# A change to a kernel

A Trainium2 kernel in Tile for eight cores. Each change is traced through the code before it is run; then its result is given, and at the end why.

## The inputs

From the reference program:

~~~python
kernel_name = 'mk_conv_preact_d1_conv_nchw256_8b64b0'
def setup_float32(seed: int = 0):
    np.random.seed(seed)
    _w = jnp.asarray
    def _rec_inputs():
        import jax
        import jax.numpy as jnp
        _gk = jax.random.key(0)
        x = 7.22e-05 + 1 * jax.random.normal(jax.random.fold_in(_gk, 1), (32, 256, 32, 32), jnp.float32)
        return x
    x = _rec_inputs()
    def _L0_conv_setup():
        import jax, jax.numpy as jnp
        import numpy as np
        N_HEADS = 8
        EMBED_C = 256
        OUT_C = 256
        MASK_CENTER = True
        def _to_multihead(t):
            B, C, S = t.shape
            return jnp.transpose(t.reshape(B, N_HEADS, C // N_HEADS, S), (0, 1, 3, 2))
        key = jax.random.key(0)
        ks = jax.random.split(key, 5)
        B, C, H, W = (32, 256, 32, 32)
        x = jax.random.normal(ks[0], (B, C, H, W), dtype=jnp.float32)
        s = 1.0 / np.sqrt(C)
        q_w = jax.random.normal(ks[1], (EMBED_C, C), dtype=jnp.float32) * s
        q_b = jax.random.normal(ks[2], (EMBED_C,), dtype=jnp.float32) * s
        kv_w = jax.random.normal(ks[3], (EMBED_C + OUT_C, C), dtype=jnp.float32) * s
        kv_b = jax.random.normal(ks[4], (EMBED_C + OUT_C,), dtype=jnp.float32) * s
        return {'x': x, 'q_w': q_w, 'q_b': q_b, 'kv_w': kv_w, 'kv_b': kv_b}
    _L0_conv_all = _L0_conv_setup()
    _L0_conv_in = {k: v for k, v in _L0_conv_all.items() if k in ('q_w', 'q_b', 'kv_w', 'kv_b', )}
    del _L0_conv_all
    return {
        "x": x,
        "L0_conv_q_w": _L0_conv_in["q_w"],
        "L0_conv_q_b": _L0_conv_in["q_b"],
        "L0_conv_kv_w": _L0_conv_in["kv_w"],
        "L0_conv_kv_b": _L0_conv_in["kv_b"],
    }
def setup_inputs():
    return {k: jnp.asarray(v).astype(jnp.bfloat16) for k, v in setup_float32(0).items()}
~~~

## The kernel

This version passes the check below.

~~~python
import concourse.bass as bass
import concourse.tile as tile
from concourse import mybir
BF = mybir.dt.bfloat16
F32 = mybir.dt.float32
ALU = mybir.AluOpType
ACTF = mybir.ActivationFunctionType
def input_shard_spec():
    return {"x": (("core_a", "core_b", "hbm"), None, None, None)}
def kernel(tc, ins, outs):
    nc = tc.nc
    x = ins["x"]
    out = outs[0]
    NI = x.shape[0]
    S = 1024
    CH = 256
    NC = S // CH
    xv = x[:, :, :, :].rearrange("b (t p) h w -> b p t (h w)", p=128)
    ov = out[:, :, :, :].rearrange("(r b) (t p) h w -> b t p r (h w)", b=NI, p=128)
    scale = 1.0 / float(32.0) ** 0.5
    DHI = 2.0**60
    from contextlib import ExitStack
    with ExitStack() as es:
        cpool = es.enter_context(tc.sbuf_pool(name="const", bufs=1))
        rpool = es.enter_context(tc.sbuf_pool(name="recv", bufs=1))
        xpool = es.enter_context(tc.sbuf_pool(name="x", bufs=1))
        qkv = es.enter_context(tc.sbuf_pool(name="qkv", bufs=2))
        ppool = es.enter_context(tc.sbuf_pool(name="p", bufs=7))
        wk = es.enter_context(tc.sbuf_pool(name="wk", bufs=2))
        sps = es.enter_context(tc.psum_pool(name="sps", bufs=3))
        ops = es.enter_context(tc.psum_pool(name="ops", bufs=2))
        recv = [[rpool.tile([128, 8, S], BF, name=f"rv{b}_{t}") for t in range(2)] for b in range(NI)]
        okall = rpool.tile([128, 8, 2], BF, name="okall")
        ecc = ExitStack()
        cc = ecc.enter_context(
            tc.collective(
                replica_groups=[list(range(8))],
                shared_outs=[recv[b][t][:] for b in range(NI) for t in range(2)] + [okall[:]],
                sems=4 * NI + 3,
            )
        )
        xt = []
        for b in range(NI):
            xt.append(xpool.tile([128, 2, S], BF, name=f"x{b}"))
        nc.sync.dma_start(out=xt[0][:, 0, :], in_=xv[0][:, 0, :])
        nc.scalar.dma_start(out=xt[0][:, 1, :], in_=xv[0][:, 1, :])
        wq = ppool.tile([128, 2, 256], BF, name="wq", tag="pt")
        nc.sync.dma_start(out=wq[:], in_=ins["L0_conv_q_w"][:, :].rearrange("(t p) c -> p t c", p=128))
        wkv = ppool.tile([128, 4, 256], BF, name="wkv", tag="pt")
        nc.sync.dma_start(out=wkv[:], in_=ins["L0_conv_kv_w"][:, :].rearrange("(t p) c -> p t c", p=128))
        bqk = cpool.tile([128, 4], BF, name="bqk")
        nc.sync.dma_start(out=bqk[:, 0:2], in_=ins["L0_conv_q_b"][:].rearrange("(t p) -> p t", p=128))
        nc.sync.dma_start(out=bqk[:, 2:4], in_=ins["L0_conv_kv_b"][0:256].rearrange("(t p) -> p t", p=128))
        bv1 = cpool.tile([1, 256], BF, name="bv1")
        nc.sync.dma_start(out=bv1[:], in_=ins["L0_conv_kv_b"][256:512].rearrange("(o c) -> o c", o=1))
        for b in range(1, NI):
            nc.sync.dma_start(out=xt[b][:], in_=xv[b])
        E = mybir.EngineType
        es.enter_context(tc.manual_schedule(engines={E.PE, E.DVE, E.Activation, E.Pool}))
        ones = cpool.tile([128, 128], BF, name="ones")
        nc.vector.memset(ones[:], 1.0)
        wact = cpool.tile([128, 1], F32, name="wact")
        nc.scalar.activation(wact[:], ones[:, 0:1], ACTF.Exp)
        ident = cpool.tile([128, 128], BF, name="ident")
        nc.gpsimd.affine_select(out=ident[:], in_=ones[:, :128], pattern=[[-1, 128]], compare_op=ALU.is_equal,
                                fill=0.0, base=0, channel_multiplier=1)
        gmat = cpool.tile([128, 128], F32, name="gmat")
        nc.vector.memset(gmat[:], 0.125)
        nc.gpsimd.affine_select(out=gmat[:], in_=gmat[:], pattern=[[-8, 16], [0, 8]], compare_op=ALU.is_ge,
                                fill=0.0, base=0, channel_multiplier=1)
        nc.gpsimd.affine_select(out=gmat[:], in_=gmat[:], pattern=[[8, 16], [0, 8]], compare_op=ALU.is_ge,
                                fill=0.0, base=7, channel_multiplier=-1)
        dsum = cpool.tile([128, 256], F32, name="dsum")
        nc.gpsimd.memset(dsum[:], 0.0)
        ext = cpool.tile([128, 4], F32, name="ext")
        okm = cpool.tile([128, 2], BF, name="okm")
        okc = cpool.tile([128, 1], F32, name="okc")
        bad = cpool.tile([1, 1], mybir.dt.int32, name="bad")
        neghalf = cpool.tile([128, 2], F32, name="neghalf")
        nc.vector.memset(neghalf[:], -0.5)
        wT = cpool.tile([128, 2, 768], BF, name="wT")
        for ct in range(2):
            tp = sps.tile([128, 768], BF, name="tp", tag="S")
            for o in range(6):
                src = wq[:, o, ct * 128 : ct * 128 + 128] if o < 2 else wkv[:, o - 2, ct * 128 : ct * 128 + 128]
                nc.tensor.transpose(tp[:, o * 128 : o * 128 + 128], src, ident[:])
            nc.scalar.copy(wT[:, ct, :], tp[:])
        bvb = cpool.tile([128, 256], BF, name="bvb")
        bp = sps.tile([128, 256], F32, name="bp", tag="S")
        nc.tensor.matmul(bp[:], lhsT=ones[0:1, 0:128], rhs=bv1[:], start=True, stop=True)
        nc.scalar.copy(bvb[:], bp[:])
        nrow = cpool.tile([1, 128], BF, name="nrow")
        dsel = cpool.tile([128, 2 * NC, 32], BF, name="dsel")
        rsel = cpool.tile([128, 2 * NC, 4, 32], BF, name="rsel")
        nu = cpool.tile([128, 5], F32, name="nu")
        def late_consts():
            nc.vector.memset(nrow[:], 1.0)
            nc.vector.memset(nrow[:].rearrange("p (h f) -> p h f", h=4)[:, :, 2 * NC - 2 : 2 * NC], 0.0)
            rs = rsel[:].rearrange("p k h f -> p f k h")[:, 0]
            for i in range(2):
                nc.vector.tensor_reduce(nu[:, i : i + 1], rs[:, 4 * i : 4 * i + 4], op=ALU.add, axis=mybir.AxisListType.XY)
            nc.vector.tensor_reduce(nu[:, 2:3], rs[:, 0:1], op=ALU.add, axis=mybir.AxisListType.XY)
            for i in (3, 4):
                nc.vector.tensor_reduce(nu[:, i : i + 1], rs[:, 2 * i - 2 : 2 * i], op=ALU.add, axis=mybir.AxisListType.XY)
            for i in (0, 1, 3, 4):
                nc.vector.tensor_scalar(nu[:, i : i + 1], nu[:, i : i + 1], -1.0, 1.0, ALU.mult, ALU.add)
        st_img = {}
        def norm_parts(b, xcuts=((0, 512), (512, 1024))):
            D = {"done": set()}
            st_img[b] = D
            def alloc():
                D["stats"] = wk.tile([128, 2, 2, 6], F32, name="stats")
                D["mv"] = wk.tile([128, 2, 2], F32, name="mv")
                D["q"] = [qkv.tile([128, S], BF, name=f"q{t}") for t in range(2)]
                D["k"] = [qkv.tile([128, S], BF, name=f"k{t}") for t in range(2)]
                D["v"] = qkv.tile([128, 8, 256], BF, name="v")
            def st(t, k):
                def f():
                    if t == 0 and k == 0:
                        alloc()
                    nc.vector.bn_stats(D["stats"][:, t, k, :], xt[b][:, t, k * 512 : k * 512 + 512])
                    if k == 1:
                        nc.vector.bn_aggr(D["mv"][:, t, :], D["stats"][:, t, :, :])
                return f
            def chain_a():
                mv = D["mv"]
                sq = wk.tile([128, 2], F32, name="sq")
                nc.vector.tensor_tensor(sq[:], mv[:, :, 0], mv[:, :, 0], ALU.mult)
                nc.vector.scalar_tensor_tensor(mv[:, :, 1], mv[:, :, 1], 1e-5, sq[:], ALU.add, ALU.add)
            def chain_b():
                mv = D["mv"]
                gp = aux()
                nc.tensor.matmul(gp[:, 0:4], lhsT=gmat[:], rhs=mv[:].rearrange("p a b -> p (a b)"), start=True, stop=True)
                gs = wk.tile([128, 2, 2], F32, name="gs")
                D["gs"] = gs
                nc.vector.tensor_copy(gs[:].rearrange("p a b -> p (a b)"), gp[:, 0:4])
                sq2 = wk.tile([128, 2], F32, name="sq2")
                nc.vector.tensor_tensor(sq2[:], gs[:, :, 0], gs[:, :, 0], ALU.mult)
                var = wk.tile([128, 2], F32, name="var")
                nc.vector.tensor_tensor(var[:], gs[:, :, 1], sq2[:], ALU.subtract)
                nc.vector.tensor_scalar(var[:], var[:], 1e-5, None, ALU.max)
                rstd = wk.tile([128, 2], F32, name="rstd")
                D["rstd"] = rstd
                nc.gpsimd.tensor_tensor(rstd[:], var[:], neghalf[:], ALU.pow)
            def xn(lo, hi):
                def f():
                    if lo == 0:
                        D["nmr"] = wk.tile([128, 2], F32, name="nmr")
                        nc.vector.scalar_tensor_tensor(D["nmr"][:], D["gs"][:, :, 0], -1.0, D["rstd"][:], ALU.mult, ALU.mult)
                        D["xn"] = qkv.tile([128, 2, S], BF, name="xn", bufs=1)
                    sl = slice(lo, hi)
                    for t in range(2):
                        nc.vector.tensor_scalar(D["xn"][:, t, sl], xt[b][:, t, sl], D["rstd"][:, t : t + 1],
                                                D["nmr"][:, t : t + 1], ALU.mult, ALU.add)
                return f
            return [st(0, 0), st(0, 1), st(1, 0), st(1, 1), chain_a, chain_b] + [xn(lo, hi) for lo, hi in xcuts]
        def aux():
            return ops.tile([128, 512], F32, name="aux", tag="od")
        def qk(b, which, t, lo, w=512, eng="v"):
            def f():
                D = st_img[b]
                D["done"].update(("qk"[which], t, i) for i in range(lo // 256, (lo + w) // 256))
                dst = D["q" if which == 0 else "k"][t]
                pp = aux()
                o = which * 256 + t * 128
                sl = slice(lo, lo + w)
                for ct in range(2):
                    nc.tensor.matmul(pp[:, :w], lhsT=wT[:, ct, o : o + 128], rhs=D["xn"][:, ct, sl],
                                     start=(ct == 0), stop=(ct == 1))
                bias = bqk[:, which * 2 + t : which * 2 + t + 1]
                if eng == "v":
                    nc.vector.tensor_scalar(dst[:, sl], pp[:, :w], bias, None, ALU.add)
                else:
                    nc.scalar.activation(dst[:, sl], pp[:, :w], ACTF.Identity, bias=bias)
            return f
        def vv(b, m):
            def f():
                D = st_img[b]
                D["done"].add(("v", m))
                pp = aux()
                for n in range(2):
                    kb = 2 * m + n
                    for ct in range(2):
                        nc.tensor.matmul(pp[:, n * 256 : n * 256 + 256], lhsT=D["xn"][:, ct, kb * 128 : kb * 128 + 128],
                                         rhs=wT[:, ct, 512:768], start=(ct == 0), stop=(ct == 1))
                nc.vector.tensor_tensor(D["v"][:, 2 * m : 2 * m + 2, :], pp[:].rearrange("p (a b) -> p a b", a=2),
                                        bvb[:].unsqueeze(1).broadcast_to([128, 2, 256]), ALU.add)
            return f
        zero = cpool.tile([128, 128], BF, name="zero")
        nc.vector.memset(zero[:], 0.0)
        def keep_warm():
            if cur.get("open"):
                od = cur["od"]
                nc.tensor.matmul(od[:, 0, :], lhsT=zero[:], rhs=wT[:, 0, 0:CH], start=False, stop=False,
                                 skip_group_check=True)
        def ensure(D, keys):
            while not all(k in D["done"] for k in keys):
                _, f, w = pq.pop(0)
                f()
                load[0] += w
        def emit_S(b, t, c, j):
            D = st_img[b]
            ensure(D, [("k", t, j), ("q", t, c)])
            Q, K = D["q"][t], D["k"][t]
            diag = j == c
            w = 384 if diag else 512
            pts = []
            for g in range(2):
                sp = sps.tile([128, 2, 512], F32, name="sp", tag="S")
                for i in range(2):
                    for u in range(2):
                        h = 2 * g + u
                        kb = 2 * j + i
                        r = slice(32 * h, 32 * h + 32)
                        lo, off = (256, 128) if diag and i == 1 else (i * 256, 0)
                        nc.tensor.matmul(sp[:, u, lo : lo + CH - off], lhsT=K[r, kb * 128 : kb * 128 + 128],
                                         rhs=Q[r, c * CH + off : c * CH + CH], start=True, stop=True)
                pt = ppool.tile([128, 2, 512], BF, name="pt")
                nc.scalar.activation(pt[:, :, :w], sp[:, :, :w], ACTF.Exp, scale=scale)
                if diag:
                    v = pt[:].rearrange("p u (i f) -> p u i f", i=2)[:, :, :, :128]
                    nc.gpsimd.affine_select(out=v, in_=v, pattern=[[0, 2], [0, 2], [1, 128]], compare_op=ALU.is_ge,
                                            fill=0.0, base=-1, channel_multiplier=-1)
                pts.append(pt)
            return pts
        cur = {}
        vq, pq, oq, fq, rq, uq = [], [], [], [], [], []
        def emit_PV(slot, pts, now):
            b, t, c, j, first, last, direct = slot
            D = st_img[b]
            ensure(D, [("v", j)])
            V = D["v"]
            if first:
                cur["od"] = ops.tile([128, 2, CH], F32, name="od", tag="od")
            od = cur["od"]
            diag = j == c
            def sum_v():
                for i in range(2):
                    lo, off = (256, 128) if diag and i == 1 else (i * 256, 0)
                    for h in range(4):
                        r = slice(32 * h, 32 * h + 32)
                        nc.tensor.matmul(od[r, 0, off:], lhsT=V[:, 2 * j + i, 128 * t + 32 * h : 128 * t + 32 * h + 32],
                                         rhs=pts[h // 2][:, h % 2, lo : lo + CH - off], start=(first and i == 0),
                                         stop=(last and i == 1), skip_group_check=True, tile_position=(0, 32 * h))
            def sum_d():
                for i in range(2):
                    lo, off = (256, 128) if diag and i == 1 else (i * 256, 0)
                    for u in range(off // 128, 2):
                        for h in range(4):
                            r = slice(32 * h, 32 * h + 32)
                            p0 = lo + 128 * u - off
                            nc.tensor.matmul(od[r, 1, 0:128], lhsT=dsel[:, 2 * c + u, :],
                                             rhs=pts[h // 2][:, h % 2, p0 : p0 + 128], start=False,
                                             stop=(last and i == 1 and u == 1), skip_group_check=True,
                                             tile_position=(0, 32 * h))
            cur["open"] = not last
            if last and direct:
                sum_d()
                sum_v()
                AX = mybir.AxisListType.X
                nc.vector.tensor_reduce(ext[:, 2:4], dsum[:].rearrange("p (a f) -> p a f", a=2), op=ALU.max, axis=AX)
                cs = slice(c * CH, c * CH + CH)
                recb = wk.tile([128, 128], BF, name="recb")
                with nc.allow_low_precision("the reciprocal is rounded to bf16 for the broadcast matmul"):
                    nc.vector.reciprocal(recb[:], od[:, 1, 0:128])
                rp = aux()
                for i in range(2):
                    nc.tensor.matmul(rp[:, i * 128 : i * 128 + 128],
                                     lhsT=rsel[:, 2 * c + i].rearrange("p a b -> p (a b)"),
                                     rhs=recb[:], start=True, stop=True)
                osb = wk.tile([128, CH], BF, name="osd", bufs=1)
                nc.scalar.copy(osb[:], od[:, 0, :])
                at = wk.tile([128, CH], BF, name="atd", bufs=1)
                nc.vector.tensor_tensor(at[:], osb[:], rp[:, 0:CH], ALU.mult)
                nc.vector.tensor_tensor(at[:], at[:], xt[b][:, t, cs], ALU.add)
                send(b, t, cc.sems[sem_of[b, t, c]], cs, at[:])
                nc.vector.tensor_reduce(ext[:, 0:1], od[:, 1, 0:128], op=ALU.max, axis=AX)
                nc.vector.tensor_reduce(ext[:, 1:2], recb[:], op=ALU.max, axis=AX)
                nc.vector.tensor_scalar(ext[:], ext[:], DHI, None, ALU.is_le)
                nc.vector.tensor_tensor(okm[:], ext[:, 0:2], ext[:, 2:4], ALU.mult)
                inc = cc.remote_dma_broadcast_einops(okall[:], okm[:], remote_sem=cc.sems[-1], repeat="R p f -> S p R f")
                cc.wait_inc(cc.sems[-1], inc, acquire=[okall[:]])
                return
            sum_v()
            sum_d()
            if first and direct:
                nc.tensor.matmul(od[:, 1, 0:128], lhsT=nrow[:], rhs=ones[0:1, :], start=False, stop=False,
                                 skip_group_check=True)
            if not last:
                return
            sem = cc.sems[sem_of[b, t, c]]
            piece = piece_of(b, t, c)
            n = len(piece)
            c0 = piece[0]
            if c == c0:
                D["o", t] = wk.tile([128, 2, CH], BF, name="osb", bufs=5)
                D["d", t] = wk.tile([128, 128], F32, name="dsb")
            osb, dsb = D["o", t], D["d", t]
            nc.vector.tensor_copy(osb[:, c - c0, :], od[:, 0, :])
            if c == c0:
                v = c0 // 2 if n == 2 else c0 + 1
                nc.vector.tensor_scalar(dsb[:], od[:, 1, 0:128], nu[:, v : v + 1], None, ALU.add)
                if c == 0:
                    nc.vector.tensor_tensor(dsb[:, 0:1], dsb[:, 0:1], nu[:, 2:3], ALU.add)
            else:
                nc.vector.tensor_tensor(dsb[:], od[:, 1, 0:128], dsb[:], ALU.add)
            if c != piece[-1]:
                return
            G = {}
            def rcp():
                G["recb"] = wk.tile([128, 128], BF, name="recb")
                with nc.allow_low_precision("the reciprocal is rounded to bf16 for the broadcast matmul"):
                    nc.vector.reciprocal(G["recb"][:], dsb[:])
                late = b == NI - 1 and t + c0 > 0
                (uq if late else rq).append((clock[0] + (1 if late else 2), rpb, 0.7))
                nc.gpsimd.tensor_tensor(dsum[:, 0:128], dsum[:, 0:128], dsb[:], ALU.add)
                nc.gpsimd.tensor_tensor(dsum[:, 128:256], dsum[:, 128:256], G["recb"][:], ALU.add)
            def rpb():
                w = n * CH
                rp = aux()
                for i in range(2 * n):
                    nc.tensor.matmul(rp[:, i * 128 : i * 128 + 128],
                                     lhsT=rsel[:, 2 * c0 + i].rearrange("p a b -> p (a b)"),
                                     rhs=G["recb"][:], start=True, stop=True)
                o2 = osb[:, :n, :].rearrange("p c f -> p (c f)")
                sl = slice(c0 * CH, c0 * CH + w)
                nc.vector.tensor_tensor(o2, o2, rp[:, :w], ALU.mult)
                eng = nc.vector if b == NI - 1 else nc.gpsimd
                eng.tensor_tensor(o2, o2, xt[b][:, t, sl], ALU.add)
                oq.append((clock[0], lambda: send(b, t, sem, sl, o2)))
            fq.append((now, rcp, 1.0))
        pieces = {(b, t): [[0, 1], [2, 3]] for b in range(NI) for t in range(2)}
        for t in range(2):
            pieces[NI - 1, t] = [[0, 1], [2], [3]]
        sem_of = {}
        for (b, t), ps in pieces.items():
            for p in ps:
                k = len(set(sem_of.values()))
                for c in p:
                    sem_of[b, t, c] = k
        def piece_of(b, t, c):
            return next(p for p in pieces[b, t] if c in p)
        def send(b, t, sem, sl, src):
            dst = recv[b][t][:, :, sl]
            inc = cc.remote_dma_broadcast_einops(dst, src, remote_sem=sem, repeat="R p f -> S p R f")
            cc.wait_inc(sem, inc, acquire=[dst])
            nc.sync.dma_start(out=ov[b, t][:, :, sl], in_=dst)
        slots = []
        for b in range(NI):
            for t in range(2):
                for c in range(NC):
                    direct = b == NI - 1 and t == 1 and c == NC - 1
                    order = [c] + list(range(c))
                    for n, j in enumerate(order):
                        slots.append((b, t, c, j, n == 0, n == len(order) - 1, direct))
        parts = norm_parts(0, ((0, 256), (256, 512), (512, 1024)))
        for f in parts[:5]:
            f()
        parts[5]()
        for k in range(2 * NC):
            nc.gpsimd.affine_select(out=rsel[:, k], in_=ones[:, :128].rearrange("p (a b) -> p a b", a=4),
                                    pattern=[[-32, 4], [0, 32]], compare_op=ALU.is_equal,
                                    fill=0.0, base=-k, channel_multiplier=1)
        nc.vector.memset(dsel[:], 0.0)
        for k in range(2 * NC):
            nc.vector.memset(dsel[:, k, k : k + 1], 1.0)
        parts[6]()
        qk(0, 1, 0, 0, 256)()
        qk(0, 0, 0, 0, 256, "a")()
        parts[7]()
        extra = {0: [qk(0, 1, 0, 256, 256), qk(0, 0, 0, 256, 256), vv(0, 0)], 1: [parts[8], qk(0, 1, 0, 512)],
                 2: [qk(0, 0, 0, 512), vv(0, 1), late_consts], 3: [vv(0, 2)]}
        pq.append((4, vv(0, 3), 0.6))
        pq.extend([(5, qk(0, 1 - i % 2, 1, 512 * (i // 2)), 0.66) for i in range(4)])
        def plan(b, at):
            p = norm_parts(b)
            units = [qk(b, 1, 0, 0), qk(b, 0, 0, 0), vv(b, 0), qk(b, 1, 0, 512), qk(b, 0, 0, 512), vv(b, 1), vv(b, 2),
                     vv(b, 3), qk(b, 1, 1, 0), qk(b, 0, 1, 0), qk(b, 1, 1, 512), qk(b, 0, 1, 512)]
            def after_a():
                p[4]()
                pq.insert(0, (clock[0] + 2, after_b, 0.4))
            def after_b():
                p[5]()
                vq.insert(0, (clock[0] + 1, p[6], 0.5))
                vq.insert(1, (clock[0] + 1, last_xn, 0.5))
            def last_xn():
                p[7]()
                pq.extend([(clock[0] + 1, f, 0.65) for f in units])
            vq.extend([(at + i, f, 0.7) for i, f in enumerate(p[:4])])
            vq.append((at + 4, after_a, 0.2))
        LAG = 2
        pend = []
        load, clock = [0.0], [0]
        def take(q, n):
            for e in q:
                if e[0] <= n:
                    q.remove(e)
                    e[1]()
                    load[0] += e[2] if len(e) > 2 else 0.0
                    return True
            return False
        def pump_pe(n):
            clock[0] = n
            load[0] = max(0.0, load[0] - 1.8)
            for f in extra.get(n, []):
                f()
            if not (take(rq, n) or (load[0] < 1.5 and take(pq, n))):
                keep_warm()
        def pump_dve(n):
            while take(fq, n):
                pass
            while load[0] < 0.9 and take(vq, n):
                pass
            while take(oq, n):
                pass
        n = 0
        for slot in slots + [None] * LAG:
            if slot is not None:
                if n % 20 == (4 if n < 20 else 0) and n // 20 + 1 < NI:
                    plan(n // 20 + 1, n)
                b, t, c, j = slot[:4]
                pend.append((slot, emit_S(b, t, c, j)))
            pump_pe(n)
            if len(pend) > LAG or slot is None:
                sl = pend.pop(0)
                emit_PV(*sl, n)
                load[0] += 0.67 if sl[0][5] else 0.0
            take(uq, n)
            pump_dve(n)
            n += 1
        while pq or vq or oq or fq or rq or uq:
            pump_pe(n)
            take(uq, n)
            pump_dve(n)
            n += 1
        vp = aux()
        nc.tensor.matmul(vp[:, 0:16], lhsT=ones[:], rhs=okall[:].rearrange("p r f -> p (r f)"), start=True, stop=True)
        nc.vector.tensor_reduce(okc[:], vp[:, 0:16], op=ALU.min, axis=mybir.AxisListType.X)
        nc.vector.tensor_scalar(bad[:], okc[0:1, :], 127.5, None, ALU.is_lt)
        ecc.close()
        anybad = nc.values_load(bad[0:1, 0:1], min_val=0, max_val=1)
        with tc.If(anybad != 0, preferred_fallthrough_block=False):
            with tc.collective(
                replica_groups=[list(range(8))],
                shared_outs=[recv[b][t][:] for b in range(NI) for t in range(2)],
                sems=2 * NI,
            ) as c2:
                U8 = mybir.dt.uint8
                win = ppool.tile([128, 2 * S], U8, name="win", tag="pt")
                sc = [ppool.tile([128, 512], F32, name=f"sc{n}", tag="pt") for n in range(2)]
                off = ppool.tile([128, 512], F32, name="off", tag="pt")
                pe = ppool.tile([128, S], BF, name="pe", tag="pt")
                pT = ppool.tile([128, 8, 128], BF, name="pT", tag="pt")
                nc.gpsimd.affine_select(out=pe[:, 0:128], in_=ones[:], pattern=[[-1, 128]], compare_op=ALU.is_gt,
                                        fill=0.0, base=0, channel_multiplier=1)
                nc.vector.memset(win[:, 0:S], 1)
                nc.vector.memset(win[:, S:], 0)
                nc.vector.tensor_copy(win[:, S : S + 128], pe[:, 0:128])
                stg = ppool.tile([128, 3, 2, 128], BF, name="stg", tag="pt")
                mx = wk.tile([128, 4], F32, name="mx")
                sm = wk.tile([128, 4], F32, name="sm")
                for b in range(NI):
                    for f in norm_parts(b):
                        f()
                    for t in range(2):
                        for which in range(2):
                            for n in range(2):
                                qk(b, which, t, 512 * n)()
                    for m in range(4):
                        vv(b, m)()
                    D = st_img[b]
                    res = D["xn"]
                    with tc.For_i(0, 8, 1) as qb:
                        qs = bass.ds(qb * 128, 128)
                        for t in range(2):
                            nc.vector.tensor_copy(stg[:, 0, t, :], D["q"][t][:, qs])
                            nc.vector.tensor_copy(stg[:, 1, t, :], xt[b][:, t, qs])
                        for t in range(2):
                            for h in range(4):
                                r = slice(32 * h, 32 * h + 32)
                                sp = sps.tile([128, 2, 512], F32, name="sp", tag="S")
                                for n in range(2):
                                    nc.tensor.matmul(sp[:, n, :], lhsT=stg[r, 0, t, :],
                                                     rhs=D["k"][t][r, n * 512 : n * 512 + 512], start=True, stop=True)
                                for n in range(2):
                                    M = win[:, bass.ds(S + 512 * n - qb * 128, 512)]
                                    nc.vector.scalar_tensor_tensor(sc[n][:], sp[:, n, :], scale, M, ALU.mult, ALU.mult)
                                    nc.vector.tensor_scalar(off[:], M, -1.0, 10000.0, ALU.add, ALU.mult)
                                    nc.vector.tensor_tensor(sc[n][:], sc[n][:], off[:], ALU.add)
                                    nc.vector.tensor_reduce(mx[:, n : n + 1], sc[n][:], op=ALU.max,
                                                            axis=mybir.AxisListType.X)
                                nc.vector.tensor_tensor(mx[:, 2:3], mx[:, 0:1], mx[:, 1:2], ALU.max)
                                nc.vector.tensor_scalar(mx[:, 3:4], mx[:, 2:3], -1.0, None, ALU.mult)
                                for n in range(2):
                                    nc.scalar.activation(pe[:, n * 512 : n * 512 + 512], sc[n][:], ACTF.Exp,
                                                         bias=mx[:, 3:4], accum_out=sm[:, n : n + 1])
                                nc.vector.tensor_tensor(sm[:, 2:3], sm[:, 0:1], sm[:, 1:2], ALU.add)
                                nc.vector.reciprocal(sm[:, 3:4], sm[:, 2:3])
                                for n in range(2):
                                    M = win[:, bass.ds(S + 512 * n - qb * 128, 512)]
                                    v = pe[:, n * 512 : n * 512 + 512]
                                    nc.vector.scalar_tensor_tensor(v, v, sm[:, 3:4], M, ALU.mult, ALU.mult)
                                tp = sps.tile([128, 8, 128], BF, name="tp2", tag="S")
                                for kb in range(8):
                                    nc.tensor.transpose(tp[:, kb, :], pe[:, kb * 128 : kb * 128 + 128], ident[:])
                                nc.vector.tensor_copy(pT[:], tp[:])
                                op = aux()
                                for kb in range(8):
                                    nc.tensor.matmul(op[r, 0:128], lhsT=D["v"][:, kb, 128 * t + 32 * h : 128 * t + 32 * h + 32],
                                                     rhs=pT[:, kb, :], start=(kb == 0), stop=(kb == 7),
                                                     tile_position=(0, 32 * h))
                                nc.vector.tensor_tensor(stg[r, 2, t, :], op[r, 0:128], stg[r, 1, t, :], ALU.add)
                        for t in range(2):
                            nc.vector.tensor_copy(res[:, t, qs], stg[:, 2, t, :])
                    for t in range(2):
                        sem = c2.sems[2 * b + t]
                        inc = c2.remote_dma_broadcast_einops(recv[b][t][:], res[:, t, :], remote_sem=sem,
                                                             repeat="R p f -> S p R f")
                        c2.wait_inc(sem, inc, acquire=[recv[b][t][:]])
                        nc.sync.dma_start(out=ov[b, t], in_=recv[b][t][:])
~~~

## The check

Each version is built for the chip and then run in the instruction-level simulator with its race detector on. The run must end, and the outputs must be finite and agree with the reference within bounds. A version can fail by a data race, a semaphore race, a deadlock, NaN or inf, wrong values, a read of memory that it has not written, or a refusal by the build. The simulator fills memory that was never written with NaN and refuses most reads of bytes that still belong to an earlier tile. Tile gives a tile its slot at its first write; tiles of one tag take their slots in the order in which the code first writes them, while other ready work may be reordered; a deadlock over slots is found when the kernel is built.

## Change 1, to the kernel above

~~~diff
--- before.py
+++ after.py
@@ -76,8 +76,20 @@
         okm = cpool.tile([128, 2], BF, name="okm")
         okc = cpool.tile([128, 1], F32, name="okc")
         bad = cpool.tile([1, 1], mybir.dt.int32, name="bad")
-        neghalf = cpool.tile([128, 2], F32, name="neghalf")
-        nc.vector.memset(neghalf[:], -0.5)
+        dsel = cpool.tile([128, 2 * NC, 32], BF, name="dsel")
+        nc.vector.memset(dsel[:], 0.0)
+        for k in range(2 * NC):
+            nc.vector.memset(dsel[:, k, k : k + 1], 1.0)
+        rsel = cpool.tile([128, 2 * NC, 4, 32], BF, name="rsel")
+        for k in range(2 * NC):
+            nc.gpsimd.affine_select(out=rsel[:, k], in_=ones[:, :128].rearrange("p (a b) -> p a b", a=4),
+                                    pattern=[[-32, 4], [0, 32]], compare_op=ALU.is_equal,
+                                    fill=0.0, base=-k, channel_multiplier=1)
+        unused = cpool.tile([1, 5, 128], BF, name="unused")
+        nc.vector.memset(unused[:], 1.0)
+        uh = unused[:].rearrange("p i (h f) -> p i h f", h=4)
+        for i, lo, hi in ((0, 0, 4), (1, 4, 8), (2, 1, 32), (3, 4, 6), (4, 6, 8)):
+            nc.vector.memset(uh[:, i, :, lo:hi], 0.0)
         wT = cpool.tile([128, 2, 768], BF, name="wT")
         for ct in range(2):
             tp = sps.tile([128, 768], BF, name="tp", tag="S")
@@ -86,24 +98,17 @@
                 nc.tensor.transpose(tp[:, o * 128 : o * 128 + 128], src, ident[:])
             nc.scalar.copy(wT[:, ct, :], tp[:])
         bvb = cpool.tile([128, 256], BF, name="bvb")
-        bp = sps.tile([128, 256], F32, name="bp", tag="S")
-        nc.tensor.matmul(bp[:], lhsT=ones[0:1, 0:128], rhs=bv1[:], start=True, stop=True)
-        nc.scalar.copy(bvb[:], bp[:])
-        nrow = cpool.tile([1, 128], BF, name="nrow")
-        dsel = cpool.tile([128, 2 * NC, 32], BF, name="dsel")
-        rsel = cpool.tile([128, 2 * NC, 4, 32], BF, name="rsel")
         nu = cpool.tile([128, 5], F32, name="nu")
-        def late_consts():
-            nc.vector.memset(nrow[:], 1.0)
-            nc.vector.memset(nrow[:].rearrange("p (h f) -> p h f", h=4)[:, :, 2 * NC - 2 : 2 * NC], 0.0)
-            rs = rsel[:].rearrange("p k h f -> p f k h")[:, 0]
-            for i in range(2):
-                nc.vector.tensor_reduce(nu[:, i : i + 1], rs[:, 4 * i : 4 * i + 4], op=ALU.add, axis=mybir.AxisListType.XY)
-            nc.vector.tensor_reduce(nu[:, 2:3], rs[:, 0:1], op=ALU.add, axis=mybir.AxisListType.XY)
-            for i in (3, 4):
-                nc.vector.tensor_reduce(nu[:, i : i + 1], rs[:, 2 * i - 2 : 2 * i], op=ALU.add, axis=mybir.AxisListType.XY)
-            for i in (0, 1, 3, 4):
-                nc.vector.tensor_scalar(nu[:, i : i + 1], nu[:, i : i + 1], -1.0, 1.0, ALU.mult, ALU.add)
+        bp = sps.tile([128, 2, 512], F32, name="bp", tag="S")
+        def spread():
+            nc.tensor.matmul(bp[:, 0, 0:256], lhsT=ones[0:1, 0:128], rhs=bv1[:], start=True, stop=True)
+            for i in range(5):
+                nc.tensor.matmul(bp[:, 0, 256 + i : 257 + i], lhsT=unused[:, i, :], rhs=ones[0:1, 0:1], start=True, stop=True)
+            nc.scalar.copy(bvb[:], bp[:, 0, 0:256])
+            nc.scalar.copy(nu[:], bp[:, 0, 256:261])
+        def warm(k, w=256):
+            for i in range(k):
+                nc.tensor.matmul(bp[:, 1, 0:w], lhsT=ident[:], rhs=xt[0][:, 0, 0:w], start=True, stop=True)
         st_img = {}
         def norm_parts(b, xcuts=((0, 512), (512, 1024))):
             D = {"done": set()}
@@ -138,20 +143,17 @@
                 nc.vector.tensor_tensor(sq2[:], gs[:, :, 0], gs[:, :, 0], ALU.mult)
                 var = wk.tile([128, 2], F32, name="var")
                 nc.vector.tensor_tensor(var[:], gs[:, :, 1], sq2[:], ALU.subtract)
-                nc.vector.tensor_scalar(var[:], var[:], 1e-5, None, ALU.max)
                 rstd = wk.tile([128, 2], F32, name="rstd")
                 D["rstd"] = rstd
-                nc.gpsimd.tensor_tensor(rstd[:], var[:], neghalf[:], ALU.pow)
+                nc.gpsimd.tensor_scalar(rstd[:], var[:], 1e-5, -0.5, ALU.max, ALU.pow)
             def xn(lo, hi):
                 def f():
                     if lo == 0:
-                        D["nmr"] = wk.tile([128, 2], F32, name="nmr")
-                        nc.vector.scalar_tensor_tensor(D["nmr"][:], D["gs"][:, :, 0], -1.0, D["rstd"][:], ALU.mult, ALU.mult)
                         D["xn"] = qkv.tile([128, 2, S], BF, name="xn", bufs=1)
                     sl = slice(lo, hi)
                     for t in range(2):
-                        nc.vector.tensor_scalar(D["xn"][:, t, sl], xt[b][:, t, sl], D["rstd"][:, t : t + 1],
-                                                D["nmr"][:, t : t + 1], ALU.mult, ALU.add)
+                        nc.vector.tensor_scalar(D["xn"][:, t, sl], xt[b][:, t, sl], D["gs"][:, t, 0:1],
+                                                D["rstd"][:, t : t + 1], ALU.subtract, ALU.mult)
                 return f
             return [st(0, 0), st(0, 1), st(1, 0), st(1, 1), chain_a, chain_b] + [xn(lo, hi) for lo, hi in xcuts]
         def aux():
@@ -284,7 +286,7 @@
             sum_v()
             sum_d()
             if first and direct:
-                nc.tensor.matmul(od[:, 1, 0:128], lhsT=nrow[:], rhs=ones[0:1, :], start=False, stop=False,
+                nc.tensor.matmul(od[:, 1, 0:128], lhsT=unused[:, 4, :], rhs=ones[0:1, :], start=False, stop=False,
                                  skip_group_check=True)
             if not last:
                 return
@@ -311,7 +313,7 @@
                 G["recb"] = wk.tile([128, 128], BF, name="recb")
                 with nc.allow_low_precision("the reciprocal is rounded to bf16 for the broadcast matmul"):
                     nc.vector.reciprocal(G["recb"][:], dsb[:])
-                late = b == NI - 1 and t + c0 > 0
+                late = b == NI - 1 and (t == 1 or c0 == 3)
                 (uq if late else rq).append((clock[0] + (1 if late else 2), rpb, 0.7))
                 nc.gpsimd.tensor_tensor(dsum[:, 0:128], dsum[:, 0:128], dsb[:], ALU.add)
                 nc.gpsimd.tensor_tensor(dsum[:, 128:256], dsum[:, 128:256], G["recb"][:], ALU.add)
@@ -357,19 +359,15 @@
         for f in parts[:5]:
             f()
         parts[5]()
-        for k in range(2 * NC):
-            nc.gpsimd.affine_select(out=rsel[:, k], in_=ones[:, :128].rearrange("p (a b) -> p a b", a=4),
-                                    pattern=[[-32, 4], [0, 32]], compare_op=ALU.is_equal,
-                                    fill=0.0, base=-k, channel_multiplier=1)
-        nc.vector.memset(dsel[:], 0.0)
-        for k in range(2 * NC):
-            nc.vector.memset(dsel[:, k, k : k + 1], 1.0)
+        warm(9)
+        spread()
         parts[6]()
         qk(0, 1, 0, 0, 256)()
         qk(0, 0, 0, 0, 256, "a")()
+        warm(4)
         parts[7]()
         extra = {0: [qk(0, 1, 0, 256, 256), qk(0, 0, 0, 256, 256), vv(0, 0)], 1: [parts[8], qk(0, 1, 0, 512)],
-                 2: [qk(0, 0, 0, 512), vv(0, 1), late_consts], 3: [vv(0, 2)]}
+                 2: [qk(0, 0, 0, 512), vv(0, 1)], 3: [vv(0, 2)]}
         pq.append((4, vv(0, 3), 0.6))
         pq.extend([(5, qk(0, 1 - i % 2, 1, 512 * (i // 2)), 0.66) for i in range(4)])
         def plan(b, at):
~~~

### Trace

1. The diff, in order.
   - Constants: `neghalf` goes. `dsel` and `rsel` are filled at the top. New `unused` [1, 5, 128] BF is written by six DVE memsets.
   - `bp` grows from [128, 256] to [128, 2, 512] F32, tag "S". `nrow` and `late_consts` go. `spread()` writes `bvb` and `nu` through PSUM. `warm()` writes `bp[:, 1]`.
   - `chain_b`: max and pow fuse into one Pool `tensor_scalar`. `xn`: `nmr` goes, and the form becomes subtract then mult.
   - `emit_PV`: the direct seed uses `unused[:, 4, :]`. `late` becomes `t == 1 or c0 == 3`.
   - Startup: `warm(9)`, `spread()` and `warm(4)` are inserted, and `late_consts` leaves `extra[2]`.

2. Does `nu` keep its values? `rsel[p,k,a,b]` is 1 where p = 32a + k.
   - Old column 0 was 1 minus the sum over k = 0..3, so 0 at rows 32h+0..3 and 1 elsewhere. The new row 0 is ones with `uh[:, 0, :, 0:4]` zeroed: equal.
   - Column 1 covers k = 4..7, new `4:8`. Column 3 covers k = 4, 5 (`2*3-2 : 6`), new `4:6`. Column 4 covers 6, 7, new `6:8`.
   - Column 2 was the bare sum for k = 0: 1 at rows 32h only. New zeros at `1:32` leave exactly that.
   - The matmul with lhsT [1, 128] and rhs `ones[0:1, 0:1]` gives [128, 1], the row turned into a column. The values 0 and 1 are exact. All five agree.

3. The direct seed: `nrow` had zeros at `2*NC-2 : 2*NC`, which is 6:8 in each head. `unused[:, 4, :]` has zeros at 6:8. Same shape [1, 128], same numbers, written at startup.

4. Can the six `start=True` matmuls in bank 0 of `bp` destroy each other? Columns are 0:256, then 256, 257, up to 260, all disjoint. The Trainium skill's PSUM page says a first matmul clears written bits over the bank, not data, and unwritten bytes keep their values. Each group here is a single matmul with `stop=True`, so no partial sum is open when bits are cleared. `nc.scalar.copy(nu[:], bp[:, 0, 256:261])` reads five columns, all written.

5. PSUM space: a "S" slot was already 2 x 512 x 4 = 4096 bytes because of `sp`, so three slots take 6 banks. Tag "od" takes 2 banks. The new `bp` is exactly 4096 bytes, total 8 banks. No growth.

6. Could `bp` hold its slot long enough to block? First writes under "S" run `tp`, `tp`, `bp`, then `sp`. `bp` is first written by `warm(9)` and takes the third slot. Its last accesses are `warm(4)` and the two scalar copies, all emitted before the first `emit_S`. The first `sp` tiles can use the slots that the wT copies release. ACT order is wT copies, bvb, nu, then the q activation. The bvb copy needs only PE work ahead of it: `warm(9)` needs `ident` and the first x DMA, the bias matmul needs `bv1`. None depends on later ACT or DVE work, so no cycle forms.

7. Does a warm write collide with the ACT read? `warm` writes `bp[:, 1, 0:256]`, the second 2 KiB bank. The copies read `bp[:, 0, ...]`, the first bank. Distinct banks run clean on the PSUM page. Within bank 0, the copies follow the matmuls by Tile's tracked dependency. Warm results are overwritten in place and never read; all inputs are finite and written.

8. Are `bvb` and `nu` written before use? `spread()` runs before `extra[0]`, whose `vv(0, 0)` first reads `bvb`. `nu` is first read in `emit_PV` when a piece opens, later still. The names are bound to tiles before the closures run. `dsel` and `rsel` are filled from `ones`, whose memset is earlier, with the former formulas.

9. Leftover names: `neghalf` was read only by the replaced pow line, `nmr` only by the replaced xn lines, `nrow` only by the seed. No stale reference remains, the fallback included, since it calls the same `norm_parts` and `vv`.

10. Normalisation: x*rstd + (-mean*rstd) becomes (x - mean)*rstd. Operands `gs[:, t, 0:1]` and `rstd[:, t:t+1]` are both F32 [128, 1], satisfying the rule that two pointer scalars share a dtype. The Pool instruction computes max(var, 1e-5) and then the power -0.5, SBUF to SBUF in F32; pow already ran on Pool as a two-input operation. PSUM is not touched by Pool, as `gs` is an SBUF copy. `gs` now lives to the last xn; it has two slots and each image's xn pieces are emitted before the next image's chain, so no slot cycle appears.

11. Space in bytes per partition.
    - recv 8 x 16384 = 131072, okall 32, x 4 x 4096 = 16384.
    - qkv 16384 + 8192 + 4096 = 28672, ppool 7 x 2048 = 14336.
    - wk: double tiles 96 + 6 x 32 + 256 + 512 + 64 = 1120, doubled 2240; plus osb 5120, osd 512, atd 512: 8384.
    - const: bqk 32, bv1 512, ones 256, wact 32, ident 256, gmat 512, dsum 1024, four small 128, dsel 512, rsel 2048, unused 1280, wT 3072, bvb 512, nu 32, zero 256: 10464.
    - Sum 209344. The skill's SBUF page gives 224 - 16, about 208 KiB. The remainder is about 3,500 bytes; growth is +1280 - 256 - 32 - 64 = 928.

12. `late`: for the last image the changed case is t = 0, c0 = 2, which moves from `uq` at clock+1 to `rq` at clock+2. If it closes at n, `rcp` runs at n and `rpb` at n+2 in `pump_pe`. Piece [3] closes four slots later, at n+4. So at most one `recb` of the two and two `osb` of five are live around it. Its `aux` takes the "od" slot beside the open `od`, and DVE's multiply frees it. The send keeps its own semaphore from `sem_of`, identically on all cores, and the drain loop still empties `rq`. If `pq` is passed over for that trip, `ensure` issues any missing unit before its reader. No order is lost.

13. Weighing: no step led to a fault. The riskiest new access is the ACT read of `bp[:, 0, 256:261]` after six start-flag matmuls in one bank; disjoint columns and bit-only clearing close it. Residual doubts are the space margin of about 3,500 bytes and the builder's acceptance of Pool `tensor_scalar` with pow. The forecast is that the version passes.

Verdict before the run: it passes the check (chance of passing: 88 in 100).

### Result

The version was refused by the build.

~~~text
AssertionError: tensor_scalar on nc.gpsimd: op0=max and op1=pow must each be one of bypass, add, subtract, mult, max, min, is_equal, is_gt, is_ge, is_le, is_lt, the Pool engine's TENSOR_SCALAR op set (neuron-cc: NCC_IXCG966 "Instruction engine check failed (Pool)"; a bit-vector op pair is a Vector-engine-only form there, NCC_IBIR766). not_equal and the bit-vector ops run on nc.vector.tensor_scalar; divide, pow, mod and abs_max on neither engine's tensor_scalar
~~~

## Trying a fix

The message says that `tensor_scalar` on Pool may use neither `op0` nor `op1` outside a printed set, which holds `max` but not `pow`; it also bars `pow` from the Vector engine's `tensor_scalar`. The change set this off in `chain_b` with `nc.gpsimd.tensor_scalar(rstd[:], var[:], 1e-5, -0.5, ALU.max, ALU.pow)`. No other `tensor_scalar` in the version uses `pow`, and this is the only one on Pool. The passing kernel raised `var` to -0.5 with a Pool `tensor_tensor`, whose second operand was `neghalf`. A repair can supply that exponent tile and the two-tensor power again. The clamp can stay on Pool as a single-operation `tensor_scalar`, so the change's removal of it from the Vector engine is kept.

~~~diff
--- before.py
+++ after.py
@@ -77,4 +77,6 @@
         okc = cpool.tile([128, 1], F32, name="okc")
         bad = cpool.tile([1, 1], mybir.dt.int32, name="bad")
+        neghalf = cpool.tile([128, 2], F32, name="neghalf")
+        nc.vector.memset(neghalf[:], -0.5)
         dsel = cpool.tile([128, 2 * NC, 32], BF, name="dsel")
         nc.vector.memset(dsel[:], 0.0)
@@ -146,5 +148,6 @@
                 rstd = wk.tile([128, 2], F32, name="rstd")
                 D["rstd"] = rstd
-                nc.gpsimd.tensor_scalar(rstd[:], var[:], 1e-5, -0.5, ALU.max, ALU.pow)
+                nc.gpsimd.tensor_scalar(var[:], var[:], 1e-5, None, ALU.max)
+                nc.gpsimd.tensor_tensor(rstd[:], var[:], neghalf[:], ALU.pow)
             def xn(lo, hi):
                 def f():
~~~

`max` is in the printed set, and the power returns to the form that passed before. The clamp and the power cover the same 128 partitions, and Tile orders the dependency through `var`. `neghalf` adds 32 bytes per partition, which leaves about 3,450 by the trace's count. The refusal may have hidden a later fault, most likely in the new `bp` matmuls or in the changed `late` timing; neither shows a broken order, so passing is likely. Chance of passing: 86 in 100.

The patched version passed the check.

The run confirms that the build accepts `max` alone as a Pool `tensor_scalar` and the power as a two-tensor Pool operation, and that the results stay within bounds; the patched version was not run on a chip. The patch cures the fault. It gives up the fusion into one Pool instruction and the removal of `neghalf`, while the clamp stays off the Vector engine. The two hunks were only tested together, and the printed code shows no other place to mend.

## Why change 1 failed

The deciding rule comes from the build's message: whether an operation is legal depends on the instruction and the engine, and each of the two operations of a Pool `tensor_scalar` is tested by itself. Before the change these lines kept the clamp in a single-operation instruction and gave the exponent as a tensor, so the power never had to be a scalar operation. Values, slots and order play no part.

On a chip. The build refuses this version, so no program exists and nothing reaches a chip.

The trace in hindsight. Step 10 went wrong. It met the exact instruction and closed it with "pow already ran on Pool as a two-input operation". That carries legality from `tensor_tensor` to `tensor_scalar`, a different instruction with its own operation set. Step 13 named "the builder's acceptance of Pool `tensor_scalar` with pow" as a residual doubt, yet ranked the `bp` read as the riskiest access.

The code printed before the run held a hint, not the rule: the old lines kept a whole tile of -0.5 and a separate `max` on the Vector engine, although a fused scalar form would have been shorter. Knowledge of the operations that Pool's `tensor_scalar` takes settles it.

Step 8 has a harmless slip: only `rsel` is filled from `ones`, while `dsel` is filled by memsets alone. Step 11's count holds: the total is 209344, the margin about 3,500 bytes and the growth 928. The patched version adds one 32-byte tile, which leaves about 3,450.

To carry over. When a change moves an operation into another instruction or onto another engine, check it against that instruction's own list there, and in a fused `tensor_scalar` check both operations; that pow builds as a Pool `tensor_tensor` does not show that the scalar form does.
